# A change to a kernel

A Trainium2 kernel in raw Bass. Each change is traced through the code before it is run; then its result is given, and at the end why.

## The inputs

The reference program's inputs, by name, type and shape:

~~~text
x: float32 [4, 56, 56, 128]
L0_conv_ln1_w: float32 [128]
L0_conv_ln1_b: float32 [128]
L0_conv_w_qkv: float32 [128, 384]
L0_conv_b_qkv: float32 [384]
L0_conv_rpb: float32 [4, 49]
L0_conv_w_proj: float32 [128, 128]
L0_conv_b_proj: float32 [128]
L0_conv_ln2_w: float32 [128]
L0_conv_ln2_b: float32 [128]
L0_conv_w_fc1: float32 [128, 512]
L0_conv_b_fc1: float32 [512]
L0_conv_w_fc2: float32 [512, 128]
L0_conv_b_fc2: float32 [128]
L1_attn_Wq: float32 [128, 128]
L1_attn_bq: float32 [128]
L1_attn_Wk: float32 [128, 128]
L1_attn_bk: float32 [128]
L1_attn_Wv: float32 [128, 128]
L1_attn_bv: float32 [128]
L1_ffn_sigma: float32 [16]
L1_ffn_phi: float32 [4096, 16]
L1_ffn_M_u: float32 [4, 3, 128, 128]
L1_ffn_M_phi_plus: float32 [4, 16, 128, 128]
L1_ffn_M_phi_minus: float32 [4, 16, 128, 128]
L1_ffn_log_weights: float32 [4]
L1_ffn_gumbel: float32 [4]
~~~

## The kernel

This version passes the check below. Parts that the changes do not touch are left out, as marked.

~~~python
import concourse.bass as bass
from concourse import mybir
from concourse.alu_op_type import AluOpType as ALU
from contextlib import ExitStack
import numpy as np
F32 = mybir.dt.float32
BF16 = mybir.dt.bfloat16
I32 = mybir.dt.int32
ACT = mybir.ActivationFunctionType
NB, T, C, NH, HD = 4, 3136, 128, 4, 32
G = 98
TB = 112
NJ = 7
ROWS = NB * NJ
PW = 62
# ... lines 16 to 18 left out
FC, NCH, SLOTS = 28, 28, 784
TERMS = [(0, 0), (0, 1), (1, 0), (0, 2), (1, 1), (2, 0), (1, 2)]
KT = 16 * len(TERMS) + 6
NT = 49
LEAD = 11
# ... lines 24 to 29 left out
class Carver:
    def __init__(self, buf):
        self.buf, self.at = buf, 0
    def part(self, dims, parts=128):
        n = int(np.prod(dims))
        v = self.buf[0:parts, self.at:self.at + n]
        self.at += n
# ... lines 37 to 43 left out
def row_of(a):
    return a.rearrange("(o p) -> o p", o=1).broadcast_to([128, a.shape[0]])
def spread_steps(plan, at, *events):
    plan.setdefault(at, []).extend(events)
def order_ab():
    first, rest, fill = {}, {}, {}
    def put(at, firsts="", rests="", fills="", n=0, half=0):
        for plan, kinds in ((first, firsts), (rest, rests), (fill, fills)):
            for k in kinds.split():
                spread_steps(plan, at, (k, 2 * n + half if k[2:] in ("mom", "norm") else n))
    for g in range(ROWS):
        b, i = g // NJ, g % NJ
        q0 = LEAD + NJ * (g - 2) - 2 if g > 1 else 3 * g
        put(q0, rests="q_mom", n=g)
        put(q0 + 1, rests="q_mom q_root", n=g, half=1)
        put(q0 + 2, rests="q_norm", n=g)
        put(q0 + 3, rests="q_norm q_pre", n=g, half=1)
        put(q0 + 4, fills="q_turn", n=g)
        put(q0 + 5, firsts="q_xt", fills="q_qk", n=g)
        put(q0 + 6, firsts="q_keep", fills="q_value", n=g)
        put(q0 + 7, firsts="q_vadd", n=g)
        m0 = LEAD + NJ * g + 13
        put(m0, fills="m_proj", n=g)
        put(m0 + 1, firsts="m_add", rests="m_mom", n=g)
        put(m0 + 2, rests="m_mom m_root", n=g, half=1)
        put(m0 + 3, rests="m_norm", n=g)
        put(m0 + 4, rests="m_norm m_mid", n=g, half=1)
        put(m0 + 5, fills="m_turn", n=g)
        put(m0 + 6, firsts="m_xt", n=g)
        put(m0 + 7, fills="m_fc1", n=g)
        put(m0 + 8, fills="m_fc1b", n=g)
        put(m0 + 9, firsts="m_gelu", fills="m_fc2", n=g)
        put(m0 + 10, firsts="m_add2", rests="c_mom", n=g)
        put(m0 + 11, rests="c_mom c_root", n=g, half=1)
        put(m0 + 12, rests="c_norm", n=g)
        put(m0 + 13, rests="c_norm", fills="m_cov", n=g, half=1)
        put(m0 + 14, firsts="c_xt c_sum", n=g)
        a0 = LEAD + NT * b + 13 + 6 * NJ + 14
# ... lines 82 to 88 stand in the diff
        put(a1 + 3, rests="u_norm", n=g)
        put(a1 + 4, rests="u_norm", n=g, half=1)
        if b == 0 and i in (3, 6):
            put(a1 + 5, rests="x_again", n=i // 4)
    put(2, rests="p_load")
    put(4, rests="p_pick")
    put(6, rests="p_root")
    for c in range(9):
        u = LEAD + 16 + 14 * c
        for half in range(2):
            put(u + 4 * half, rests="p_fetch", n=2 * c + half)
            for i in range(2):
                put(u + 4 * half + i + 2, rests="p_mix", n=4 * c + 2 * half + i)
        put(u + 8, rests="p_sum", fills="p_turn", n=c)
        for i in range(3):
            put(u + 9 + 2 * i, firsts="p_cast", n=3 * c + i)
        for i in range(2):
            put(u + 10 + 2 * i, firsts="p_rest", n=2 * c + i)
    p = LEAD + NT * 3 + 1
    put(p, rests="p_phi p_vload")
    for c in range(7):
        if c < 6:
            put(p + 3 + 6 * c, rests="p_vload", n=c + 1)
        for half in range(2):
            put(p + 4 + 6 * c + half, fills="p_vdft", n=2 * c + half)
# ... lines 114 to 137 stand in the diff
        n = u - LEAD
        if u in (1, 3, 7):
            order.append(("setup", (1, 3, 7).index(u) + 1))
        order += [(k, n - lag) for lag, k in ((1, "smax"), (5, "keep")) if 0 <= n - lag < tiles] + first.get(u, [])
        for lag, k in ((7, "row"), (3, "inv"), (4, "turn"), (3, "snorm"), (2, "prob"), (6, "out"), (4, "v_load"),
                       (0, "scores")):
            if 0 <= n - lag < tiles and (k != "row" or (n - lag) % NJ == NJ - 1):
                order.append((k, n - lag))
        order += rest.get(u, []) + fill.get(u, [])
    return order
EMPTIED = {"q_turn": ("xtq q_xt",), "q_qk": ("q q_keep", "k q_keep"), "q_value": ("v q_vadd",), "m_proj": ("x1 m_add",),
           "m_turn": ("xtm m_xt",), "m_fc1": ("hid m_gelu", "hid m_gelu"), "m_fc1b": ("hid m_gelu", "hid m_gelu"),
           "m_fc2": ("x2 m_add2",), "m_cov": ("csum c_sum", "xta c_xt"), "a_kv": ("kvb a_kv",), "a_sum": ("kvs a_sum",),
           "a_apply": ("t2 a_add",), "p_turn": ("rest p_rest",), "p_vdft": ("vf p_vf",)}
def bank_table(order):
    at = {event: i for i, event in enumerate(order)}
    table, banks = {}, [(-1, None)] * 4
    for k, n in order:
        for f, by in enumerate(EMPTIED.get(k, ())):
            signal, event = by.split()
            if k == "p_vdft" and n % 2:
                table[k, n, f] = (table[k, n - 1, f][0], None)
                continue
            i = min(range(4), key=lambda i: banks[i][0])
            table[k, n, f] = (i, banks[i][1])
            by, done = {"m_fc1": (n, 4 * n + f + 1), "m_fc1b": (n, 4 * n + f + 3), "p_turn": (2 * n, 2 * n + 1),
                        "p_vdft": (n // 2, n // 2 + 1)}.get(k, (n, n + 1))
            banks[i] = (at[event, by], (signal, done))
    return table
class Front:
    def __init__(self, nc, ctx, D, S, chains):
        self.D, self.S = D, S
        self.dve_steps, self.pool_steps = chains["dve"], chains["pool"]
        self.order = order_ab()
        self.banks = bank_table(self.order)
# ... lines 173 to 180 stand in the diff
        self.ident = sb("ident", [128, 128])
        z = Carver(D["zone"])
        self.oT = [z.part([448]) for _ in range(3)]
        self.XNm, self.XNu = ([z.part([4, 128], TB) for _ in range(2)] for _ in range(2))
        self.XNc = [z.part([4, 132], TB) for _ in range(2)]
        self.XTm = z.part([448])
        self.XTa = [z.part([448]) for _ in range(8)]
        self.HT = z.part([4, 448])
        self.mv = [[z.part([4, 2], TB) for _ in range(2)] for _ in range(4)]
        self.rs = [[z.part([4], TB) for _ in range(2)] for _ in range(4)]
        self.nb = [z.part([4], TB) for _ in range(2)]
        self.wqkv, self.wpr, self.wf1, self.wf2, self.wl1 = (
            z.part([384]), z.part([128]), z.part([512]), z.part([4, 128]), z.part([3, 128]))
        self.biasN = z.part([2, 140])
        self.rowb = z.part([6, 128])
        self.kv = z.part([5, 128])
# ... lines 197 to 203 stand in the diff
        self.PT = [w.part([512], G) for _ in range(3)]
        self.VC = [w.part([2, 128], G) for _ in range(4)]
        self.VS = [w.part([512], TB) for _ in range(2)]
        self.XNq = [w.part([4, 128], TB) for _ in range(2)]
        self.XTq = [w.part([448]) for _ in range(2)]
        self.ML = [z.part([2, 128]) for _ in range(4)]
        self.mp, self.mm, self.dif = (z.part([2, 128]) for _ in range(3))
        w = Carver(sb("prep", [128, 1408]))
        self.mr = w.part([512])
        self.mo = [w.part([256]).bitcast(BF16) for _ in range(3)]
        self.lg, self.tm, self.sg = w.part([8]), w.part([24]), w.part([4])
        self.mk = w.part([4, 8])
        A, K0 = self.qT[0], self.kP[0].rearrange("p a b -> p (a b)")
        self.vp = [A[0:64, 784 * i:784 * i + 784].bitcast(BF16) for i in range(3)]
        self.ph = A[0:G, 2352:2864].rearrange("p (a x) -> p a x", a=8)
        self.vf = A[0:64, 2864:3088]
        self.vd = [K0[0:G, 1792 * i:1792 * i + 1792].rearrange("p (a x) -> p a x", a=8) for i in range(2)]
        self.spec = Spectrum(D, S, self)
    def row(self, g):
        return self.XR[:, g % (3 * NJ), :]
    def rows(self, g):
        return self.row(g).rearrange("j (m c) -> j m c", m=4)
# ... lines 226 to 228 left out
    def bank(self, e, k, n, f=0):
# ... lines 230 to 239 left out
    def tensor(self, e):
        S = self.S
        po = self.psum[6]
        for k, n in self.order:
# ... lines 244 to 260 left out
            elif k == "scores":
                b, i, x = n // NT, n // 7 % 7, n % 7
                if x == 0:
                    e.wait_ge(S["q"], n // 7 + 1)
                    e.wait_ge(S["k"], NJ * b + min(i + 1, NJ - 1) + 1)
                if n:
                    e.wait_ge(S["lmax"], n)
                at = 448 * i + 64 * x
                for j in range(2):
                    r = 8 * i + 4 * j
                    for h in range(NH):
                        hs, c = slice(32 * h, 32 * h + 32), 32 * ((h + j) % NH)
                        ins = e.matmul(self.psum[2 + j][c:c + 32, 0:140], self.qT[b % 2][hs, at + 32 * j:at + 32 * j + 32],
                                       self.kP[b % 2][hs, r:r + 10, 8 * x:8 * x + 14], start=True, stop=True,
# ... lines 275 to 285 left out
            elif k == "out":
# ... lines 287 to 292 left out
                for c in range(2):
                    for h in range(NH):
                        at = 256 * c + 32 * h
                        both = bass.AP(pt.tensor, pt.offset + at, [list(pt.ap[0]), [128 + 32 * ((h + 1) % NH - h), 2], [1, 32]])
# ... lines 297 to 333 left out
            elif k == "a_kv":
                p = self.bank(e, k, n)
                e.wait_ge(S["csum"], NJ * n + NJ)
                e.matmul(p[:, 0:128], self.cs[n % 2][:, 0:128], self.wl1[:, 2, :], start=True, stop=True)
# ... lines 338 to 343 left out
            elif k == "a_apply":
                p = self.bank(e, k, n)
                e.wait_ge(S["xta"], n + 1)
                e.wait_ge(S["kvw"], 2 * (n // NJ) + 2)
# ... lines 348 to 353 left out
            elif k == "p_turn":
# ... lines 355 to 357 left out
                for i, (m, wide) in enumerate(halves):
                    for t in range(wide):
                        at = 256 * i + 128 * t
                        ins = e.transpose(p[:, at:at + 128], m[:, t, :], self.ident[:, :])
# ... lines 362 to 372 left out
    def scalar(self, e):
        S, col = self.S, self.col
        for k, n in self.order:
# ... lines 376 to 393 left out
            elif k == "q_keep":
                b, i = n // NJ, n % NJ
                if n == 0:
                    e.wait_ge(S["qbias"], 1)
                if i == 0 and b >= 2:
                    e.wait_ge(S["scores"], NT * (b - 1))
                e.wait_ge(S["qmm"], n + 1)
                p = self.filled("q_qk", n, 0)[:, 0:448]
                e.activation(self.qT[b % 2][:, 448 * i:448 * i + 448].rearrange("c (x r w) -> c r x w", x=7, r=8),
# ... lines 403 to 408 left out
                e.activation(self.kP[b % 2][:, 3 + 8 * i:11 + 8 * i, 3:59], p.rearrange("c (r w) -> c r w", w=56),
# ... lines 410 to 456 left out
            elif k == "p_cast":
# ... lines 458 to 463 left out
                if c:
                    e.wait_ge(S[f"d_mo{i}"], 32 * c)
# ... lines 466 to 501 left out
    def vector(self, v):
        S, ch = self.S, self.dve_steps
        for k, n in self.order:
            if k == "setup" and n == 0:
                v.wait_ge(S["one0"], 2)
            elif k == "q_mom":
                g, h = n // 2, n % 2
                if h == 0 and g < 21 and g % NJ == 0:
                    v.wait_ge(S[f"d_x{g // NJ}"], 16)
# ... lines 511 to 515 left out
            elif k == "q_vadd":
# ... lines 517 to 521 left out
                v.tensor_tensor(self.VS[n % 2].rearrange("j (m c) -> j m c", m=4),
                                self.filled("q_value", n)[0:TB, :].rearrange("j (m c) -> j m c", m=4),
                                self.rowb[0:TB, 0:1, :].broadcast_to([TB, 4, 128]), ALU.add).then_inc(S["v"], 1)
# ... lines 525 to 560 left out
            elif k == "c_sum":
                c, p = self.cs[n // NJ % 2][:, 0:129], self.filled("m_cov", n, 0)[:, 0:129]
                v.wait_ge(S["cov"], n + 1)
                if n % NJ == 0:
# ... lines 565 to 568 left out
            elif k == "a_kv":
# ... lines 570 to 572 left out
                if n:
                    v.wait_ge(S["app"], NJ * n)
                    v.wait_ge(S["addkv"], NJ * n)
                v.wait_ge(S["csum"], NJ * n + NJ)
                ch.tick(v.scalar_tensor_tensor(kv[:, 2, :], rb[:, 5, :], self.cs[n % 2][:, 128:129], p[:, 0:128], ALU.mult, ALU.add))
                v.scalar_tensor_tensor(kv[:, 3, :], rb[:, 5, :], float(T), p[:, 128:256], ALU.mult, ALU.add).then_inc(S["kvb"], 1)
# ... lines 579 to 596 left out
            elif k == "u_norm":
# ... lines 598 to 600 left out
                self.normed(v, 3, n, self.XNu[g % 2]).then_inc(S["xnu"], 1)
# ... lines 602 to 634 left out
            elif k == "p_cut":
                cs = slice(224 * n, 224 * n + 224)
                v.wait_ge(S["vf"], n + 1)
                ch.tick(v.tensor_copy(self.vp[0][:, cs], self.vf))
                for i in (1, 2):
                    v.wait_ge(ch.sem, ch.n)
                    ch.tick(v.tensor_tensor(self.vf, self.vf, self.vp[i - 1][:, cs], ALU.subtract))
                    v.wait_ge(ch.sem, ch.n)
                    ins = v.tensor_copy(self.vp[i][:, cs], self.vf)
# ... lines 644 to 647 left out
        S, ch, w, lg, tm, mk = self.S, self.dve_steps, self.D["wsel"], self.lg, self.tm, self.mk
# ... lines 649 to 679 left out
        S, w = self.S, self.D["wsel"]
# ... lines 681 to 711 left out
    def gpsimd(self, q):
        S, ch = self.S, self.pool_steps
        for k, n in self.order:
            if k == "setup" and n == 0:
# ... lines 716 to 719 left out
                q.memset(self.kP[0][:, :, :], 0.0).then_inc(S["kzero"], 1)
# ... lines 721 to 726 left out
            elif k == "setup" and n == 3:
# ... lines 728 to 734 left out
                q.memset(self.kP[1][:, :, :], 0.0).then_inc(S["kzero"], 1)
            elif k in ("q_root", "m_root", "c_root", "u_root"):
                self.inverse_root(q, {"q_root": 0, "m_root": 1, "c_root": 2, "u_root": 3}[k], n)
            elif k == "snorm":
# ... lines 739 to 741 left out
                r = self.mx[n % 4][:, 4:6].rearrange("p (j o) -> p j o", o=1).broadcast_to([128, 2, 140])
                if n == 0:
                    q.wait_ge(ch.sem, ch.n)
                q.tensor_tensor(self.inner(self.PN[n % 3]), self.PB[n % 3], r, ALU.mult).then_inc(S["pn"], 1)
            elif k == "q_pre":
                if n == 0:
                    q.wait_ge(S["d_rest"], self.n_rest)
                q.wait_ge(S["xnq"], 2 * n + 2)
                q.tensor_tensor(self.rows(n), self.rows(n), self.rowb[0:TB, 1:2, :].broadcast_to([TB, 4, 128]),
                                ALU.add).then_inc(S["addp"], 1)
            elif k == "m_mid":
                q.wait_ge(S["xnm"], 2 * n + 2)
                q.tensor_tensor(self.rows(n), self.rows(n), self.rowb[0:TB, 2:3, :].broadcast_to([TB, 4, 128]),
                                ALU.add).then_inc(S["addf"], 1)
            elif k == "a_kv":
                q.wait_ge(S["csum"], NJ * n + NJ)
                if n:
                    q.wait_ge(S["kvmm"], n)
                q.tensor_scalar(self.kv[:, 1, :], self.ones, self.cs[n % 2][:, 128:129], None, ALU.mult).then_inc(S["kv1"], 1)
            elif k == "a_pre":
                q.wait_ge(S["xnc"], 2 * n + 2)
                q.wait_ge(S["kvw"], 2 * (n // NJ) + 2)
                q.tensor_tensor(self.rows(n), self.rows(n), self.kv[0:TB, 4:5, :].broadcast_to([TB, 4, 128]),
                                ALU.add).then_inc(S["addkv"], 1)
            elif k == "p_load":
# ... lines 767 to 783 stand in the diff
            "r w c -> (r w) c").rearrange("(J m p) c -> p J m c", J=NJ, m=4)[:, J0:J1])
    @staticmethod
    def tokens(A, g):
        b, i = g // NJ, g % NJ
        return A[b].rearrange("s (m c) -> (s m) c", m=4)[448 * i:448 * i + 448].rearrange("(m p) c -> p m c", m=4)
    n_rest = 16 * (2 + 4 + 5 + 3 + 3)
    def setup(self, e, part):
        S, D, col = self.S, self.D, self.col
        zero = self.PT[2]
        biasD = D["biasD"]
        by_head = [biasD[:, 32 * j:32 * j + 32, 56 * j:56 * j + 140] for j in range(2)]
        if part == 0:
            self.load_x(e, 0, 0, NJ).then_inc(S["d_x0"], 16)
            e.dma_start(self.ident[:, :], D["c_id"]).then_inc(S["d_first"], 16)
            e.dma_start(self.wqkv, D["w_qkv"]).then_inc(S["d_first"], 16)
            for i, a in enumerate((D["ln1_w"], D["ln1_b"], D["b_qkv"][0:128], D["b_qkv"][128:256])):
                e.dma_start(col[:, i:i + 1], col_of(a)).then_inc(S["d_first"], 16)
            e.dma_start(self.rowb[:, 0, :], row_of(D["b_qkv"][256:384])).then_inc(S["d_bv"], 16)
            e.wait_ge(S["big"], 1)
            for j in range(2):
                e.dma_start(by_head[j], self.biasN[:, j, :]).then_inc(S["d_big"], 16)
        elif part == 2:
# ... lines 806 to 812 left out
            for b in range(NB):
                for r in (0, PW - 3):
                    e.dma_start(D["Vd"][b, r:r + 3].rearrange("r w c -> (r w c)").rearrange("(p n) -> p n", p=93),
                                zero[0:93, 0:256]).then_inc(S["d_zero"], 16)
                for c in (0, PW - 3):
                    e.dma_start(D["Vd"][b, 3:PW - 3, c:c + 3, :].rearrange("r w c -> r (w c)"),
# ... lines 819 to 823 left out
        elif part == 1:
            self.load_x(e, 1, 0, NJ).then_inc(S["d_x1"], 16)
            for i, a in enumerate((D["ln2_w"], D["ln2_b"])):
# ... lines 827 to 829 left out
            for i, a in enumerate((D["b_proj"], D["b_fc2"], D["bq"], D["bk"], D["bv"])):
# ... lines 831 to 834 left out
            for i, a in enumerate((D["Wq"], D["Wk"], D["Wv"])):
                e.dma_start(self.wl1[:, i, :], a).then_inc(S["d_rest"], 16)
            self.load_x(e, 2, 0, NJ).then_inc(S["d_x2"], 16)
    def sync(self, e):
        S, D = self.S, self.D
        for k, n in self.order:
            if k == "setup":
                self.setup(e, n)
            elif k == "q_vadd":
                b, i = n // NJ, n % NJ
# ... lines 845 to 848 left out
            elif k == "v_load":
                b, i, x = n // NT, n // 7 % 7, n % 7
                if n == 0:
                    e.wait_ge(S["d_zero"], 16 * 16)
                if x == 0:
                    done = NJ * b + min(i + 1, NJ - 1) + 1
# ... lines 855 to 861 left out
            elif k == "a_add":
                e.wait_ge(S["t2"], n + 1)
                e.dma_start(self.tokens(D["T2"], n), self.rows(n)).then_inc(
                    S["d_t2a" if n < 4 else "d_t2b" if n < 7 else "d_t2" if n < 21 else "d_t2c"], 16)
            elif k == "u_norm" and n % 2:
                g = n // 2
                e.wait_ge(S["xnu"], n + 1)
# ... lines 869 to 872 left out
            elif k == "p_load":
                e.dma_start(self.lg[:, 0:4], row_of(D["log_w"])).then_inc(S["d_pick"], 16)
                e.dma_start(self.lg[:, 4:8], row_of(D["gumbel"])).then_inc(S["d_pick"], 16)
                e.dma_start(self.mk, D["c_msk"].rearrange("(o i) j -> o i j", o=1).broadcast_to([128, 4, 8])).then_inc(S["d_pick"], 16)
# ... lines 877 to 891 left out
            elif k == "p_cast":
                c, i = n // 3, n % 3
                e.wait_ge(S["cast"], n + 1)
                if c < 8:
                    for par in range(2):
                        dst = D["Mbf"][par, i, 2 * c:2 * c + 2].rearrange("k (e d) -> e k d", d=128)
                        e.dma_start(dst, self.mo[i][:, 256 * par:256 * par + 256].rearrange("e (k d) -> e k d", k=2)
                                    ).then_inc(S[f"d_mo{i}"], 16)
                else:
                    for t in range(2):
                        wide = (2, 1)[t]
                        dst = D["MUd"][i, 2 * t:2 * t + wide].rearrange("k (e d) -> e k d", d=128)
                        e.dma_start(dst, self.mo[i][:, 256 * t:256 * t + 128 * wide].rearrange("e (k d) -> e k d", d=128)
                                    ).then_inc(S[f"d_mo{i}"], 16)
            elif k == "p_phi":
                e.wait_ge(S["scores"], 3 * NT)
                phv = D["phi"][0:3136].rearrange("(a j m) k -> j a m k", j=G, m=4)
                for a in range(8):
                    e.dma_start(self.ph[:, a, :].rearrange("j (m k) -> j m k", m=4), phv[:, a]).then_inc(S["d_phi"], 16)
            elif k == "p_vload":
                if n >= 2:
                    e.wait_ge(S["vmul"], 2 * n - 2)
                e.dma_start(self.vd[n % 2], D["c_vdft"][:, :, 224 * n:224 * n + 224]).then_inc(S[f"d_vd{n % 2}"], 16)
            elif k == "p_store":
                e.wait_ge(S["vcut"], 7)
                for i, (_, t) in enumerate(TERMS):
                    for q in range(4):
                        e.dma_start(D["VbD"][q % 2, 16 * i:16 * i + 16, :, 56 * (q // 2):56 * (q // 2) + 56],
                                    self.vp[t][16 * q:16 * q + 16, :].rearrange("k (c x) -> k c x", c=NCH)).then_inc(S["d_vb"], 16)
# ... lines 921 to 927 stand in the diff
    csum kv1 kvmm kvb kv2 kvsum kvs kvw xta app addkv t2 xnu rstd0 rstd1 rstd2 rstd3 var0 var1 var2 var3
    pset pz pexp mixed mturn cast rest sqrt root vmul vf vcut d_sg
    d_x0 d_x1 d_x2 d_x3 d_x4 d_first d_bv d_big d_rpb d_zero d_bias d_rest d_vs0 d_vs1 d_vc0 d_vc1 d_vc2 d_vc3
    d_t2 d_t2a d_t2b d_t2c d_un0 d_un1 d_pick d_phi d_ml0 d_ml1 d_ml2 d_ml3 d_mo0 d_mo1 d_mo2 d_vd0 d_vd1 d_vb d_ar
""").split()
class Spectrum:
    def __init__(self, D, S, front):
        self.D, self.S, self.f = D, S, front
        XR, W = front.XR, front.W
        self.psum = D["psum"]
        self.F = XR[0:G, 7:21, :].rearrange("p a b -> p (a b)")[:, 0:6272].rearrange("p (c a x) -> p c a x", c=2, a=4)
        self.U = [v.rearrange("d (s m r) -> d s m r", m=4, r=2)
                  for v in (front.kP[1].rearrange("p a b -> p (a b)")[:, 0:3136], front.qT[1][:, :])]
        w = Carver(W)
        self.UA, self.UR, self.EV, self.OD = ([w.part([4, 256], G) for _ in range(2)] for _ in range(4))
        self.rev = w.part([G], G)
    def slot(self, i):
        return self.psum[(2, 3, 4, 6)[i % 4]]
    def wait_slot(self, e, i):
        if i >= 4:
            w, r = (i - 4) // 10, (i - 4) % 10
            if r < 2:
                e.wait_ge(self.S["evod"], 2 * w + r + 1)
            else:
                e.wait_ge(self.S["fu"], 8 * w + r - 1)
    def tensor(self, e, k, n):
        S = self.S
        if k == "f_turn":
            w, a = n // 2, n % 2
            if n == 0:
                e.wait_ge(S["d_fwd"], 32)
                e.wait_ge(S["lmax"], NB * NT)
                e.wait_ge(S["keep"], NB * NT)
                e.wait_ge(S["orow"], ROWS)
# ... lines 962 to 980 left out
    def scalar(self, e, k, n):
        S = self.S
        if k == "f_dft":
# ... lines 984 to 988 left out
            e.activation(self.U[blk][:, :, 2 * (w % 2) + m, c ^ blk], self.slot(10 * w + 2 + j)[:, 0:392], ACT.Copy).then_inc(S["fu"], 1)
    def vector(self, v, k, n):
        S = self.S
# ... lines 992 to 1002 left out
    def sync(self, e, k, n):
        S, D = self.S, self.D
        if k == "f_tables":
            e.wait_ge(S["d_t2"], 16 * 14)
            e.wait_ge(S["xnu"], 42)
            e.dma_start(self.rev[:, :], D["c_rev"]).then_inc(S["d_fwd"], 16)
            e.dma_start(self.F, D["c_fwd"]).then_inc(S["d_fwd"], 16)
        elif k == "f_load":
            b, mp = n // 2, n % 2
            rows = lambda x: D["Un"][b, 392 * x:392 * x + 392, 256 * mp:256 * mp + 256].rearrange("(a p) x -> p a x", p=G)
            if n == 0:
                e.wait_ge(S["pv"], NB * NT)
                e.wait_ge(S["d_un0"], 16 * 11)
                e.wait_ge(S["d_un1"], 16 * 10)
            if n == 6:
                e.wait_ge(S["d_un0"], 16 * 14)
                e.wait_ge(S["d_un1"], 16 * 14)
            if n >= 2:
                e.wait_ge(S["evod"], 2 * (n - 2) + 2)
            e.dma_start(self.UA[n % 2], rows(0)).then_inc(S[f"d_u{n % 2}"], 16)
            e.dma_start(self.UR[n % 2], rows(1)).then_inc(S[f"d_u{n % 2}"], 16)
        elif k == "f_store":
            b, blk = n // 2, n % 2
            e.wait_ge(S["fu"], 16 * b + 8 + 4 * blk + 4)
# ... lines 1027 to 1032 stand in the diff
        self.D, self.S, self.pool_steps = D, S, chains["pool"]
        sb = lambda name, shape, dt=F32: ctx.enter_context(nc.sbuf_tensor(name, shape, dt))
# ... lines 1035 to 1049 stand in the diff
            if s % 4 == 0 and P + 1 < NCH // 2:
                out += [("v_load", P + 1, 0), ("load", 2 * P + 3, 0)]
            if s % 4 == 3 and 2 * P + 4 < NCH:
                out.append(("load", 2 * P + 4, 0))
            if s == last - 1:
                out.append(("ahead", 0, 0))
            if s == last:
                out.append(("inverse", 0, 0))
            for j in range(8):
                if s < last:
                    out += [("filter", s + 1, 2 * j), ("filter", s + 1, 2 * j + 1)]
                out += [("sums", s, i) for i in range(28 * j // 8, 28 * (j + 1) // 8)]
            if s % 2:
                out.append(("store", s // 2, 0))
        return out
    def pair(self, t):
        return self.banks[:, 1024 * (t % 2):1024 * (t % 2) + 1024].rearrange("p (e x) -> p e x", x=256)[:, :, 0:224]
    def tensor(self, e):
        S = self.S
        for k, s, i in self.order():
            P, half, par = s // 4, s // 2 % 2, s % 2
# ... lines 1071 to 1083 stand in the diff
                ins.then_inc(S["gmm"], 1)
            elif k == "sums":
                gp, q = i // 2, (par, 2 + par)[i % 2]
                ch, bk = gp // 7, gp // 4
                p = self.banks[:, 2048 + 128 * gp:2176 + 128 * gp]
                if i == 0:
                    e.wait_ge(S["gm_act"], 8 * (s + 1))
                    e.wait_ge(S["gm_dve"], 8 * (s + 1))
                if s % 4 == 0 and i in (0, 14):
                    e.wait_ge(S["u7"], 2 * P + ch + 1)
                if par == 0 and i % 8 == 0 and s >= 2:
                    e.wait_ge(S["ys"], 4 * (s // 2 - 1) + bk + 1)
                for x in range(4):
                    sl = 4 * (gp % 7) + x
                    r = 112 * ch + ((q // 2) * FC + sl) * 2
                    ins = e.matmul(p[32 * x:32 * x + 32, :], self.U7[(2 * P + ch) % 3][:, sl, 8 * (3 - q):8 * (3 - q) + 32],
                                   self.Gm[:, par, r:r + 2, :], start=par == 0 and i % 8 == 0,
                                   stop=par == 1 and i in (7, 15, 23, 27), tile_position=(0, 32 * x))
                ins.then_inc(S["sums"], 1)
# ... lines 1103 to 1108 stand in the diff
    def scalar(self, e):
        S = self.S
        for k, s, i in self.order():
            if k == "filter" and i % 2 == 0:
                dst, src = self.evict_filter(e, s, i)
                e.activation(dst, src, ACT.Copy).then_inc(S["gm_act"], 1)
            elif k == "sums" and s % 2 and i in (7, 15, 23, 27):
                bk, n = i // 8, 2 if i == 27 else 4
                e.wait_ge(S["sums"], 28 * s + i + 1)
                if s >= 2:
                    e.wait_ge(S["d_y"], 64 * (s // 2))
                e.activation(self.YS[:, 4 * bk:4 * bk + n, :].rearrange("p g x -> p (g x)"),
                             self.banks[:, 2048 + 512 * bk:2048 + 512 * bk + 128 * n], ACT.Copy).then_inc(S["ys"], 1)
    def vector(self, v):
        S = self.S
        for k, s, i in self.order():
            if k == "filter" and i % 2:
                dst, src = self.evict_filter(v, s, i)
                v.tensor_copy(dst, src).then_inc(S["gm_dve"], 1)
    def gpsimd(self, q):
        S, ch = self.S, self.pool_steps
        x = self.tmp[:, :, :]
        for k, c, _ in self.order():
            if k != "load":
                continue
            u, u7, w = self.UL, self.U7[c % 3], self.TW[c % 2]
            a = u7.rearrange("d s (m r b) -> d s m r b", m=7, r=2)
            s4 = u.rearrange("d b s (m r) -> d s m r b", m=4, r=2)
            cc = [w[:, i, :].rearrange("d (s o) -> d s o", o=1).broadcast_to([128, FC, 4]) for i in range(3)]
            q.wait_ge(S["d_ul"], 16 * (c + 1))
            if c >= 3:
                q.wait_ge(S["sums"], 28 * (4 * ((c - 3) // 2) + 3) + 14 * ((c - 3) % 2 + 1))
            q.tensor_copy(u7[:, :, 24:56].rearrange("d s (x b) -> d s x b", b=4), u.rearrange("d b s x -> d s x b"))
            q.wait_ge(S[f"d_tw{c % 2}"], 16 * (c // 2 + 1))
            if c:
                q.wait_ge(S["u7"], c)
            for m in range(3):
                R, I = s4[:, :, m + 1, 0, :], s4[:, :, m + 1, 1, :]
                q.tensor_tensor(x, I, cc[1], ALU.mult)
                ch.tick(q.tensor_tensor(a[:, :, m, 0, :], R, cc[0], ALU.mult))
                q.wait_ge(ch.sem, ch.n)
                ch.tick(q.tensor_tensor(a[:, :, m, 0, :], a[:, :, m, 0, :], x, ALU.add))
                q.wait_ge(ch.sem, ch.n)
                q.tensor_tensor(x, R, cc[1], ALU.mult)
                ch.tick(q.tensor_tensor(a[:, :, m, 1, :], I, cc[2], ALU.mult))
                q.wait_ge(ch.sem, ch.n)
                ins = q.tensor_tensor(a[:, :, m, 1, :], a[:, :, m, 1, :], x, ALU.subtract)
                if m < 2:
                    ch.tick(ins)
                    q.wait_ge(ch.sem, ch.n)
                else:
                    ins.then_inc(S["u7"], 1)
    def sync(self, e):
        S, D = self.S, self.D
        for k, c, _ in self.order():
# ... lines 1164 to 1176 stand in the diff
                            ).then_inc(S["d_ul"], 16)
            elif k == "store":
                e.wait_ge(S["ys"], 4 * c + 4)
                P, half = c // 2, c % 2
                for x in range(4):
                    e.dma_start(D["Yd"][56 * P:56 * P + 56].rearrange("(g s) r h x -> s r g h x", s=4)[x, :, :, half, :],
                                self.YS[32 * x:32 * x + 32, :, :]).then_inc(S["d_y"], 16)
            elif k == "ahead":
                e.wait_ge(S["gmm"], 16 * (Filters.STAGES - 1))
                e.wait_ge(S["d_y"], 64 * (NCH - 2))
                for a in range(7):
                    load_y(e, D, D["YL0"], a, 0, 0).then_inc(S["d_yl0"], 16)
            elif k == "inverse":
                e.wait_ge(S["gmm"], 16 * Filters.STAGES)
# ... lines 1191 to 1197 stand in the diff
class Inverse:
    def __init__(self, nc, ctx, D, S):
        self.D, self.S = D, S
        sb = lambda name, shape, dt=F32: ctx.enter_context(nc.sbuf_tensor(name, shape, dt))
        self.psum = D["psum"]
        self.YL = [D["YL0"], sb("YL1", [G, 8192])]
        self.rev = sb("rev2", [G, G])
        self.YC = [sb(f"YC{i}", [G, 2, 8, 2, 128]) for i in range(2)]
        self.RN = [sb(f"RN{i}", [G, 2, 4, 256]) for i in range(2)]
        self.S2 = [sb(f"S2{i}", [G, 256]) for i in range(2)]
        self.TT = [sb(f"TT{i}", [G, 2, 256]) for i in range(2)]
        self.out = D["out"].rearrange("b h w c -> b (h w c)").rearrange("b (j x) -> b j x", x=512)
    def rows(self, A, n, k):
        b, pp = n // 2, n % 2
        return A[b, 392 * k:392 * k + 392, 256 * pp:256 * pp + 256].rearrange("(a p) x -> p a x", p=G)
    def bank(self, kind, t):
        i = (2 * t - 1 if t else 0) if kind == "sum" else 2 * t + 2
        return i
    def wait_bank(self, e, i):
        if i >= 8:
            j = i - 8
            if j == 0 or j % 2:
                e.wait_ge(self.S["tsum"], (j + 1) // 2 + 1)
            else:
                e.wait_ge(self.S["turned"], (j - 2) // 2 + 1)
    def tensor(self, e):
        S, D = self.S, self.D
        e.wait_ge(S["d_iv"], 16)
# ... lines 1226 to 1247 left out
        S = self.S
# ... lines 1249 to 1253 left out
    def combine(self, v, n, part):
        S, h, k = self.S, part // 2, part % 2
# ... lines 1256 to 1261 left out
        hs, op = slice(8 * h, 8 * h + 8), (ALU.subtract, ALU.add)[k]
# ... lines 1263 to 1270 left out
        S, w = self.S, self.D["wsel"]
# ... lines 1272 to 1296 left out
    def sync(self, e):
        S, D = self.S, self.D
        e.dma_start(self.rev[:, :], D["c_rev"]).then_inc(S["d_rev"], 16)
        for a in range(8):
            load_y(e, D, self.YL[1], a, 0, 1).then_inc(S["d_yl1"], 16)
# ... lines 1302 to 1317 left out
        e.wait_ge(S["d_o0"], 32 * 4)
        e.wait_ge(S["d_o1"], 32 * 4)
INVERSE_SIGNALS = "d_rev ycs yc idft half tdif tsum tmm turned kept d_rn0 d_rn1 d_o0 d_o1".split()
def program(nc, x, ln1_w, ln1_b, w_qkv, b_qkv, rpb, w_proj, b_proj, ln2_w, ln2_b, w_fc1, b_fc1, w_fc2, b_fc2,
            Wq, bq, Wk, bk, Wv, bv, sigma, phi, M_u, M_pp, M_pm, log_w, gumbel,
            c_id, c_fwd, c_vdft, c_tw, c_inv, c_ar, c_msk, c_rev, out):
    with ExitStack() as ctx:
        names = FRONT_SIGNALS + SPECTRUM_SIGNALS + FILTER_SIGNALS + INVERSE_SIGNALS + ["filter_end"]
        S = {n: ctx.enter_context(nc.semaphore(n)) for n in names}
        chains = {n: Chain(ctx.enter_context(nc.semaphore(f"chain_{n}"))) for n in ("dve", "pool")}
        dr = lambda name, shape, dt=F32: nc.dram_tensor(name, shape, dt, kind="Internal").ap()
        banks = ctx.enter_context(nc.psum_tensor("banks", [128, 8 * 512], F32))
        zone = ctx.enter_context(nc.sbuf_tensor("zone", [128, 16384], F32))
        D = dict(x=x, ln1_w=ln1_w, ln1_b=ln1_b, w_qkv=w_qkv, b_qkv=b_qkv, rpb=rpb, w_proj=w_proj, b_proj=b_proj,
                 ln2_w=ln2_w, ln2_b=ln2_b, w_fc1=w_fc1, b_fc1=b_fc1, w_fc2=w_fc2, b_fc2=b_fc2,
                 Wq=Wq, bq=bq, Wk=Wk, bk=bk, Wv=Wv, bv=bv, sigma=sigma, phi=phi, M_u=M_u, M_pp=M_pp, M_pm=M_pm,
                 log_w=log_w, gumbel=gumbel, c_id=c_id, c_fwd=c_fwd, c_vdft=c_vdft, c_tw=c_tw, c_inv=c_inv,
                 c_ar=c_ar, c_msk=c_msk, c_rev=c_rev, out=out, zone=zone,
                 Vd=dr("Vd", [NB, PW, PW, C]), biasD=dr("biasD", [NH, 64, 196]), T2=dr("T2", [NB, SLOTS, 512]),
                 Un=dr("Un", [NB, SLOTS, 512]), Ud=dr("Ud", [128, NB, SLOTS * 8]), Yd=dr("Yd", [SLOTS, 32, 2, 128]),
                 Mbf=dr("Mbf", [2, 3, 16, 16384], BF16), MUd=dr("MUd", [3, 3, 16384], BF16),
                 VbD=dr("VbD", [2, KT, NCH, 112], BF16), psum=[banks[:, 512 * i:512 * i + 512] for i in range(8)],
# ... lines 1340 to 1345 stand in the diff
            front.tensor(pe)
            front.scalar(act)
# ... lines 1348 to 1358 stand in the diff
            filters.scalar(act)
            filters.vector(dve)
            filters.gpsimd(pool)
            filters.sync(sp)
            for e in (pe, act, dve, pool):
                e.drain().then_inc(S["filter_end"], 1)
            for e in (pe, act, dve, pool, sp):
                e.wait_ge(S["filter_end"], 4)
                e.wait_ge(S["d_y"], 64 * NCH)
        with ExitStack() as c2:
            inverse = Inverse(nc, c2, D, S)
            inverse.tensor(pe)
            inverse.scalar(act)
            inverse.vector(dve)
            inverse.sync(sp)
def tables():
    NP_, J = 1568, 784
    even = np.arange(0, 784, 2)
    odd = np.arange(1, 784, 2)
    slots = np.concatenate([even, odd])
    j = np.arange(392)[:, None] + 0.5
    th = lambda a, f: 2 * np.pi * a * f / NP_
# ... lines 1381 to 1388 left out
    V = np.empty((784, 784, 2))
    V[:, :, 0] = np.cos(th(jj, fs))
    V[:, :, 1] = -np.sin(th(jj, fs))
    V[:, 0, 1] = np.cos(th(jj[:, 0], 784.0))
    vdft = V.reshape(8, 98, 1568).transpose(1, 0, 2)
# ... lines 1394 to 1409 left out
def shape_constants():
    fwd, vdft, tw, inv = tables()
    ar = np.zeros((2, 6, NCH, 2, FC, 2), np.float32)
# ... lines 1413 to 1417 left out
    return {"c_id": np.eye(128, dtype=np.float32), "c_fwd": fwd, "c_vdft": vdft, "c_tw": tw, "c_inv": inv,
# ... lines 1419 to 1436 left out
~~~

## The check

Each version is built for the chip and then run in the instruction-level simulator with its race detector on. The run must end, and the outputs must be finite and agree with the reference within bounds. A version can fail by a data race, a semaphore race, a deadlock, NaN or inf, wrong values, a read of memory that it has not written, or a refusal by the build. The simulator fills memory that was never written with NaN and refuses most reads of bytes that still belong to an earlier tile.

## Change 1, to the kernel above

~~~diff
--- before.py
+++ after.py
@@ -82,7 +82,7 @@
         if i == 0:
             put(a0, fills="a_kv", n=b)
             put(a0 + 2, fills="a_sum", n=b)
-        a1 = a0 + 3 + (NJ, NJ, 5, 1)[b] * i
+        a1 = a0 + 3 + (NJ, NJ, 4, 1)[b] * i
         put(a1, rests="a_pre", fills="a_apply", n=g)
         put(a1 + 1, firsts="a_add", rests="u_mom", n=g)
         put(a1 + 2, rests="u_mom u_root", n=g, half=1)
@@ -114,24 +114,26 @@
         put(p + 6 + 6 * c, firsts="p_vf", n=c)
         put(p + 7 + 6 * c, rests="p_cut", n=c)
     put(p + 45, rests="p_store")
-    f = LEAD + NT * 4 + 10
+    f = LEAD + NT * 4 + 7
     put(f - 1, rests="f_tables")
     for w in range(2):
         put(f - 1, rests="f_load", n=w)
-    jobs = [(w, i) for w in range(2 * NB) for i in range(10)]
-    late = f + 28
-    for at, (w, i) in enumerate(jobs):
-        u = f + 5 + at // 4 if w < 6 else late + at // 4
-        if i == 0 and 0 < w < 7:
-            put(u if w < 5 else late, rests="f_load", n=w + 1)
-        if w == 6 and i == 0:
-            put(late, rests="w_load")
+    for at, (w, i) in enumerate((w, i) for w in range(2 * NB) for i in range(10)):
+        u = f + 4 + at // 2 if w < 6 else f + 34 + (at - 60) // 4
+        if i == 0 and 0 < w < 5:
+            put(u, rests="f_load", n=w + 1)
         if i < 2:
             put(u, rests="f_turn", n=2 * w + i)
         else:
             put(u, rests="f_dft", n=8 * w + i - 2)
         if w % 2 and i in (5, 9):
             put(u, rests="f_store", n=w - 1 + (i == 9))
+    put(f + 27, rests="f_load", n=6)
+    put(f + 28, rests="w_load", n=0)
+    put(f + 29, rests="w_load", n=1)
+    put(f + 30, rests="f_load", n=7)
+    put(f + 31, rests="w_load", n=2)
+    put(f + 32, rests="w_load g_load", n=3)
     order = [("setup", 0)]
     tiles = NB * NT
     for u in range(max(max(first), max(rest), max(fill)) + 1):
@@ -173,8 +175,9 @@
         sb = lambda name, shape, dt=F32: ctx.enter_context(nc.sbuf_tensor(name, shape, dt))
         self.psum = D["psum"]
         self.XR = sb("XR", [TB, 3 * NJ, 512])
-        self.qT = [sb(f"qT{i}", [128, T]) for i in range(2)]
-        self.kP = [sb(f"kP{i}", [128, PW, PW]) for i in range(2)]
+        self.W = sb("W", [128, 8672])
+        kp0, qt1, qt0, kp1 = sb("kP0", [128, PW, PW]), sb("qT1", [128, T]), sb("qT0", [128, T]), sb("kP1", [128, PW, PW])
+        self.qT, self.kP = [qt0, qt1], [kp0, kp1]
         self.mx = [sb(f"mx{i}", [128, 6]) for i in range(4)]
         self.st = sb("st", [TB, 4, 6])
         self.col = sb("col", [128, 16])
@@ -197,7 +200,6 @@
         self.cs = [z.part([132]) for _ in range(2)]
         self.ones = z.part([128])
         self.half = z.part([4])
-        self.W = sb("W", [128, 9280])
         w = Carver(self.W)
         self.SB, self.PB = ([w.part([2, 140]) for _ in range(3)] for _ in range(2))
         self.PN = [w.part([2, 196]) for _ in range(3)]
@@ -767,17 +769,18 @@
                 q.memset(self.sg, 1.0).then_inc(S["pset"], 1)
                 for par in range(2):
                     q.dma_start(self.D["VbD"][par, 112:118], self.D["c_ar"][par]).then_inc(S["d_ar"], 16)
-    def load_weights(self, e):
+    def load_weights(self, e, n):
         S, D = self.S, self.D
         M = D["zone"][:, :].bitcast(BF16).rearrange("p (a x) -> p a x", a=2)
-        e.wait_ge(S["xnu"], 2 * ROWS)
-        for i in range(3):
-            e.wait_ge(S[f"d_mo{i}"], 32 * 9)
-        for par in range(2):
-            for k, (m, _) in enumerate(TERMS):
-                e.dma_start(M[16 * k:16 * k + 16, par, :], D["Mbf"][par, m]).then_inc(S["d_m"], 16)
-            for r, tap in ((112, par), (115, 2)):
-                e.dma_start(M[r:r + 3, par, :], D["MUd"][:, tap, :]).then_inc(S["d_m"], 16)
+        if n == 0:
+            e.wait_ge(S["xnu"], 2 * ROWS)
+            for i in range(3):
+                e.wait_ge(S[f"d_mo{i}"], 32 * 9)
+        par, cs = n % 2, slice(8192 * (n // 2), 8192 * (n // 2) + 8192)
+        for k, (m, _) in enumerate(TERMS):
+            e.dma_start(M[16 * k:16 * k + 16, par, cs], D["Mbf"][par, m][:, cs]).then_inc(S[f"d_m{n}"], 16)
+        for r, tap in ((112, par), (115, 2)):
+            e.dma_start(M[r:r + 3, par, cs], D["MUd"][:, tap, cs]).then_inc(S[f"d_m{n}"], 16)
     def load_x(self, e, b, J0, J1):
         s0 = NJ * (b % 3)
         return e.dma_start(self.XR[:, s0 + J0:s0 + J1, :].rearrange("p J (m c) -> p J m c", m=4), self.D["x"][b].rearrange(
@@ -921,7 +924,13 @@
             elif k in ("f_tables", "f_load", "f_store"):
                 self.spec.sync(e, k, n)
             elif k == "w_load":
-                self.load_weights(e)
+                self.load_weights(e, n)
+            elif k == "g_load":
+                e.wait_ge(S["d_vb"], 16 * 28)
+                e.wait_ge(S["d_ar"], 32)
+                load_spectra(e, D, S, 0)
+                for c in range(2):
+                    load_twiddles(e, D, S, c)
 FRONT_SIGNALS = ("""
     big one0 zero kzero qbias bias scores lmax prob inv pn turn keep pv orow
     tq xnq xtq qmm q kmm k vmm v proj x1 addp xnm addf tm xtm fc1 hid fc2 x2 xnc cov tc
@@ -1027,6 +1036,12 @@
             e.dma_start(D["Ud"][:, b, 3136 * blk:3136 * blk + 3136], self.U[blk].rearrange("d s m r -> d (s m r)")
                         ).then_inc(S[f"d_ud{blk}"], 16)
 SPECTRUM_SIGNALS = "d_fwd d_u0 d_u1 d_ud0 d_ud1 revmm evod dft fu".split()
+def load_spectra(e, D, S, c):
+    return e.dma_start(D["V"][c % 2].rearrange("k a (c x) -> k a c x", c=2),
+                       D["VbD"][:, :, 2 * c:2 * c + 2, :].rearrange("a k c x -> k a c x")).then_inc(S[f"d_v{c % 2}"], 16)
+def load_twiddles(e, D, S, c):
+    return e.dma_start(D["TW"][c % 2][:, :, :], D["c_tw"][:, FC * c:FC * c + FC].rearrange("(o a) s -> o a s", o=1
+                       ).broadcast_to([128, 3, FC])).then_inc(S[f"d_tw{c % 2}"], 16)
 class Filters:
     STAGES = 2 * NCH
     def __init__(self, nc, ctx, D, S, chains):
@@ -1035,15 +1050,13 @@
         self.banks = D["banks"]
         self.M = D["zone"][:, :].bitcast(BF16)[0:KT].rearrange("p (a e d) -> p a e d", a=2, e=128)
         self.Gm = sb("Gm", [128, 2, 224, 64])
-        self.V = [sb(f"V{i}", [KT, 2, 224], BF16) for i in range(2)]
-        self.TW = [sb(f"TW{i}", [128, 3, FC]) for i in range(2)]
-        self.UL = sb("UL", [128, NB, FC, 8])
+        self.V, self.TW, self.UL = D["V"], D["TW"], D["UL"]
         self.U7 = [sb(f"U7{i}", [128, FC, 56]) for i in range(3)]
         self.tmp = sb("tmp", [128, FC, 4])
         self.YS = sb("YS", [128, 14, 128])
     @staticmethod
     def order():
-        out = [("v_load", 0, 0), ("load", 0, 0), ("load", 1, 0), ("load", 2, 0)] + [("filter", 0, i) for i in range(16)]
+        out = [("load", 0, 0), ("load", 1, 0), ("load", 2, 0)] + [("filter", 0, i) for i in range(16)]
         last = Filters.STAGES - 1
         for s in range(last + 1):
             P = s // 4
@@ -1071,13 +1084,15 @@
             if k == "filter":
                 t = 16 * s + i
                 if i == 0:
-                    if s == 0:
-                        e.wait_ge(S["d_m"], 16 * 18)
+                    if s < 4:
+                        e.wait_ge(S[f"d_m{s}"], 16 * 9)
                     if s % 4 == 0:
                         e.wait_ge(S[f"d_v{P % 2}"], 16 * (P // 2 + 1))
                 if t >= 2:
                     e.wait_ge(S["gm_dve" if t % 2 else "gm_act"], t // 2)
                 pt = self.pair(t)
+                if t == 1:
+                    e.wait_ge(S["fu"], 8 * 2 * NB)
                 for q in range(4):
                     ins = e.matmul(pt[:, q, :], self.M[:, par, 64 * half + 4 * i + q, :], self.V[P % 2][:, par, :],
                                    start=True, stop=True)
@@ -1103,6 +1118,8 @@
     def evict_filter(self, e, s, i):
         t = 16 * s + i
         e.wait_ge(self.S["gmm"], t + 1)
+        if s == 1 and i < 2:
+            e.wait_ge(self.S["d_ud1"], 64)
         if s >= 2 and i < 2:
             e.wait_ge(self.S["sums"], 28 * (s - 1))
         return self.Gm[:, s % 2, :, 4 * i:4 * i + 4], self.pair(t).rearrange("d e x -> d x e")
@@ -1164,13 +1181,13 @@
             if k == "v_load":
                 if c >= 2:
                     e.wait_ge(S["gmm"], 64 * (c - 1))
-                e.dma_start(self.V[c % 2].rearrange("k a (c x) -> k a c x", c=2),
-                            D["VbD"][:, :, 2 * c:2 * c + 2, :].rearrange("a k c x -> k a c x")).then_inc(S[f"d_v{c % 2}"], 16)
+                load_spectra(e, D, S, c)
             elif k == "load":
                 if c >= 2:
                     e.wait_ge(S["u7"], c - 1)
-                e.dma_start(self.TW[c % 2][:, :, :], D["c_tw"][:, FC * c:FC * c + FC].rearrange("(o a) s -> o a s", o=1
-                            ).broadcast_to([128, 3, FC])).then_inc(S[f"d_tw{c % 2}"], 16)
+                    load_twiddles(e, D, S, c)
+                if c in (0, 14):
+                    e.wait_ge(S["d_ud0" if c == 0 else "d_ud1"], 64)
                 if c:
                     e.wait_ge(S["u7"], c)
                 e.dma_start(self.UL.rearrange("d b s x -> d b (s x)"), D["Ud"][:, :, FC * 8 * c:FC * 8 * c + FC * 8]
@@ -1191,7 +1208,7 @@
                 e.dma_start(D["IV"], D["c_inv"]).then_inc(S["d_iv"], 16)
         e.wait_ge(S["d_y"], 64 * NCH)
         load_y(e, D, D["YL0"], 7, 0, 0).then_inc(S["d_yl0"], 16)
-FILTER_SIGNALS = "gmm gm_act gm_dve u7 sums ys d_m d_v0 d_v1 d_tw0 d_tw1 d_ul d_y d_yl0 d_yl1 d_iv".split()
+FILTER_SIGNALS = "gmm gm_act gm_dve u7 sums ys d_m0 d_m1 d_m2 d_m3 d_v0 d_v1 d_tw0 d_tw1 d_ul d_y d_yl0 d_yl1 d_iv".split()
 def load_y(e, D, yl, a, b, pp):
     src = D["Yd"][G * a:G * a + G].rearrange("s (p r b) h x -> s b p r (h x)", r=2, b=4)[:, b, 2 * pp:2 * pp + 2]
     return e.dma_start(yl[:, 1024 * a:1024 * a + 1024].rearrange("s (p r x) -> s p r x", p=2, r=2), src)
@@ -1340,6 +1357,9 @@
                  wsel=ctx.enter_context(nc.sbuf_tensor("wsel", [128, 24], F32)),
                  IV=zone[0:G, 8192:14464].rearrange("p (c a x) -> p c a x", c=2, a=8),
                  YL0=zone[0:G, 0:8192], banks=banks)
+        D["V"] = [ctx.enter_context(nc.sbuf_tensor(f"V{i}", [KT, 2, 224], BF16)) for i in range(2)]
+        D["TW"] = [ctx.enter_context(nc.sbuf_tensor(f"TW{i}", [128, 3, FC], F32)) for i in range(2)]
+        D["UL"] = ctx.enter_context(nc.sbuf_tensor("UL", [128, NB, FC, 8], F32))
         pe, act, dve, pool, sp = nc.tensor, nc.scalar, nc.vector, nc.gpsimd, nc.sync
         with ExitStack() as c2:
             front = Front(nc, c2, D, S, chains)
@@ -1348,11 +1368,9 @@
             front.vector(dve)
             front.gpsimd(pool)
             front.sync(sp)
-            for e in (pe, act, dve, pool):
-                e.wait_ge(S["d_ud0"], 64)
-                e.wait_ge(S["d_ud1"], 64)
-            for name, n in (("d_t2c", 112), ("d_vb", 16 * 28), ("d_ar", 32), ("d_ud0", 64), ("d_ud1", 64)):
-                sp.wait_ge(S[name], n)
+            for e in (act, dve):
+                e.wait_ge(S["d_t2c"], 112)
+            sp.wait_ge(S["d_t2c"], 112)
         with ExitStack() as c2:
             filters = Filters(nc, c2, D, S, chains)
             filters.tensor(pe)
~~~

### Trace

1. Hunks in order.
- a1 stride for b=2: 5 becomes 4 (XNu, mv[3], rs[3], xnu, t2).
- f moves from 217 to 214; the f_turn/f_dft/f_load steps are respaced; w_load splits into four; g_load is new.
- W is allocated after XR and shrinks 9280 to 8672; order becomes kP0, qT1, qT0, kP1.
- load_weights(n): par = n%2, column half n//2, semaphores d_m0..3.
- g_load in Front.sync loads V[0], TW[0], TW[1].
- Filters: V, TW, UL move to the outer context; waits d_m{s}, fu at t==1, d_ud1 in evict_filter, d_ud0/d_ud1 in "load".
- program: the d_ud0/d_ud1 barrier on pe, act, dve, pool is removed; act, dve and sp wait only on d_t2c.

2. W size. Front carve: SB, PB 6×280=1680; PN 3×392=1176; PT 1536; VC 1024; VS 1024; XNq 1024; XTq 896. The sum is 8360. Spectrum carve: 8×1024+98=8290. Both fit in 8672. The old 9280 also had slack.

3. Stride 4. For b=2, a0=11+98+13+42+14=178 and a1=181+4i, last 205. u_norm half 1 of row g lands at a1+4, the step of the next row's a_pre/a_apply. XNu, mv and rs are doubled by g%2, and b=3 runs at stride 1 with the same buffers. u_norm of g=20 ends at step 209, before f_tables at 213, whose wait is xnu≥42. The `f_load` n=0 waits d_un0≥176 and d_un1≥160 (rows 0..20) are met by stores issued earlier on SP.

4. Tiles: 196 tiles, last scores at u=206, out at 212, row at 213. f_tables and f_load 0,1 at 213 sit in rest, after out(195) at 212. The first f_turn is at 218 and waits lmax, keep, orow, all issued earlier. No cycle here.

5. b=3: a0=227, a1=230+i, the last u_norm at 236+4=240. f_load 6 is at f+27=241 and waits d_un≥224, from stores issued before it. w_load 0 at 242 waits xnu≥56, available at 240. f_load 6 waits evod≥10 (w=4 turns): at=40,41 gives u=238, earlier. f_load 7 at 244 waits evod≥12: w=5 turns at=50,51 give u=243, earlier. w=6 starts at u=248, after its load. f_loads 2..5 come from w=1..4. All eight are issued.

6. Weights. M columns are 16384 bf16 = e×d, so cs half n//2 covers e 0..63 or 64..127. Stage s has par=s%2, half=s//2%2 and reads e=64·half+4i+q, so stage s<4 matches n=s. Each n issues 7+2=9 DMAs, 144=16×9. The zone is overwritten after xnu≥56 as before; Spectrum uses XR, kP[1], qT[1] and W, not the zone.

7. V and TW: d_v0 gets 16 from g_load; PE waits 16 at s=0. d_tw0, d_tw1 get 16 each; gpsimd waits 16·(c//2+1). load c≥2 adds the rest. d_vb and d_ar waits moved with the load. UL chunk c reads Ud columns 224c..; c=13 ends at 3136, so c<14 needs only d_ud0, c=14 starts blk 1. Those counts close.

8. Aliasing of Filters tiles over freed Front tiles, in fp32 words from the start of c2, assuming in-order allocation (padding is not printed). Front: XR 0–10752, W 10752–19424, kP0 19424–23268, qT1 23268–26404, qT0 26404–29540, kP1 29540–33384. Filters: Gm 0–28672 (Gm[:,0] 0–14336, Gm[:,1] 14336–28672), U7 28672–33376 (1568 each: 28672, 30240, 31808), tmp 33376–33488, YS 33488–35280.

9. Gm[:,0] covers XR and W to 3584 words in (UA[0], UA[1], UR[0], part of UR[1]). Writers are act and dve at s=0, after gmm≥t+1. t=0 is evicted on ACT: PE has issued all f_dft matmuls before it, which read F in XR and complete in order (TensorE page: matmuls complete in program order). T2 stores from XR: d_t2c≥112 on act and dve; d_t2 was waited on SP before f_tables, which PE follows through d_fwd. d_t2a, d_t2b tie to x_again, whose lines are left out. UA/UR readers precede the last f_dft through evod. Each eviction writes a strided 4-of-64 slice across the whole half, with the same cover.

10. Gm[:,1] covers the rest of W, kP0, qT1 (U[1]) and part of qT0. U[1] is read by the d_ud1 stores; `e.wait_ge(self.S["d_ud1"], 64)` at s==1, i<2 covers both ACT (i=0) and DVE (i=1). qT0's vp is read by p_store; d_vb reaches PE through g_load and d_v0, then gmm. Closed.

11. U7 and tmp lie over qT0's tail and kP1. U[0] is kP1 words 0–3136, 29540–32676, overlapping U7[0..2]. Pool waits d_ul≥16(c+1); the first UL load follows `e.wait_ge(S["d_ud0"...], 64)` on SP. So all U[0] stores are complete before Pool writes. vf in qT0 is ordered by d_vb. tmp spills onto mx, st, col and part of ident at 33384+; their last readers precede fu, hence d_ud0. YS is written at s=1 after sums, which follow u7.

12. PSUM. pair(0) is banks 0–1, pair(1) banks 2–3. Spectrum slots use 2, 3, 4, 6; t==1 waits fu≥64, the total 8 per w × 8, so every f_dft eviction is done. f_turn slots are freed by evod before their f_dft. Sums write banks 4–7 later on PE, after that wait. Does anything of Front still read banks 0–1 at t=0? The `bank` mapping is left out. The last table users are a_apply/a_add of g=27. The weights load waits xnu≥56, which follows t2 of row 27 through u_mom; PE waits d_m0 at t=0. That chain closes it.

13. Pool has no end wait now. Its first Filters action waits d_ul; the chain semaphore continues unchanged. PE's V, M reads are guarded as in steps 6 and 7.

14. DRAM reuse: d_ud0≥64 needs f_store n=0,2,4,6. The store index is w−1+(i==9) for odd w, giving 0..7, all on SP before the Filters section. f_store n waits fu≥16b+12+4blk; for b=3, blk 0 it is 60, issued at i=5 of w=7 (j=0..3 gives 60). Consistent.

15. Space. Front gains V 2×896 B, TW 2×336 B, UL 3584 B = 6048 B and loses 608×4=2432 B, net +3616 B. Front words: zone 16384, wsel 24, new 1512, c2 33384, mx 24, st 24, col 16, ident 128, prep 1408: 52904 words = 211616 B. The SBUF page gives about 208 KiB usable; about 1,200 B remain for padding. Filters: 16384+24+1512+35280=53200 words = 212800 B, the same as before. Inverse now carries 6048 B more: YL1 8192, rev 98, YC 8192, RN 4096, S2 512, TT 1024 = 22114, plus 17920 = 40034 words, far under. Front stays below the Filters total, which built already.

16. Weighing. No fault is certain. The riskiest new accesses are Pool's U7 writes over U[0], closed by the d_ud0 wait before the first UL load, and Gm[:,1] over U[1], closed by the d_ud1 wait; both depend on the layout of step 8. A race from padding or unseen readers remains possible, space less so. The forecast is a pass.

Verdict before the run: it passes the check (chance of passing: 66 in 100).

### Result

The version passed the check. It also gave the right result on a Trainium2 chip.

## Why change 1 passed

A near version failed with a data race:

~~~text
PsumBankConflict: PSUM bank conflict (core 0): PE WRITE(banks) and the earlier Activation READ(banks) both use PSUM bank 2, partitions 0-31, and nothing orders them: the earlier instruction is Activation instruction #1078 and engine PE is only synchronized with Activation instructions through #1077.
Prior Instruction I-10069 : ACT Activation wait:S[dft]>=61 out=[dt.float32@qT1_set+5:[[3136, 128], [8, 392]]] in=[dt.float32@banks_set+1024:[[4096, 128], [1, 392]], 0, 1, 0] func=ActivationFunctionType.Copy  update:S[fu]++1
[cut]
~~~

From that version to this one:

~~~diff
--- before.py
+++ after.py
@@ -1092,4 +1092,6 @@
                     e.wait_ge(S["gm_dve" if t % 2 else "gm_act"], t // 2)
                 pt = self.pair(t)
+                if t == 1:
+                    e.wait_ge(S["fu"], 8 * 2 * NB)
                 for q in range(4):
                     ins = e.matmul(pt[:, q, :], self.M[:, par, 64 * half + 4 * i + q, :], self.V[P % 2][:, par, :],
~~~

The easiest break was PSUM. The change removes the barrier in which PE waited on `d_ud0` and `d_ud1` after Front; those stores follow `fu`, so the barrier ordered every Spectrum eviction before the first filter matmul. `pair(t)` starts at column `1024 * (t % 2)`, so t=1 writes banks 2 and 3, and `slot(i)` cycles through banks 2, 3, 4, 6. `wait_slot` covers only slot i−4, so PE's last Spectrum matmul (slot 79) waits for `fu`≥60, leaving the evictions of slots 76 to 79 unordered.

The near version's message matches: the Activation waiting on `S[dft]>=61` reads `banks_set+1024`, bank 2. By the code that is f_dft n=60, slot 76, and PE is synchronized only through #1077, the instruction before it. The printed message is cut before it identifies the PE write; by the code, the next PE write to bank 2 after slot 76 is the filter matmul at t=1, where the added wait stands.

The rule comes from the message and from the Trainium skill, "PSUM — Partial Sum Buffer": two engines' accesses to one bank and quadrant must be ordered, here by a semaphore wait, or the chip can raise a collision error if they fall at the same time. `e.wait_ge(S["fu"], 8 * 2 * NB)` at t==1 waits for all 64 evictions, which also frees banks 4 and 6 for the later sums. The chip run of this version was right; the near version on a chip: not run.

The trace in hindsight. The forecast was right. Step 12 decided it: fu≥64 frees banks 2, 3, 4, 6; step 16 left this access out of its riskiest.

Step 14's "i=5 of w=7 (j=0..3 gives 60)" holds: f_store waits 16·3+8+0+4=60, reached by f_dft n=59 at i=5. Step 4's "out at 212" holds (195+6+11). Step 15's "the same as before" holds by sum. 

Steps 8, 10 and 11 assumed in-order allocation without padding; steps 9 and 12 rested on left-out lines (x_again, `bank`). The pass settles the race, padding and space doubts for the check.

To carry over. When a barrier between two phases of a raw Bass kernel is removed, list the PSUM banks that the next phase's first matmuls write and confirm PE waits for the last ACT or DVE eviction of each, since rotating slot waits cover only earlier slots.
